# A change to a kernel

A Trainium2 kernel in Tile for eight cores. Each change is traced through the code before it is run; then its result is given, and at the end why.

## The inputs

From the reference program:

~~~python
kernel_name = 'mk_conv_attn_hybrid_d2_conv_nchw512_r2_1d8b85'
~~~

The reference program's inputs, by name, type and shape, before any split over the cores:

~~~text
x: bfloat16 [8, 256, 32, 32]
L0_conv_gn_w: bfloat16 [256]
L0_conv_gn_b: bfloat16 [256]
L0_conv_w_qkv: bfloat16 [768, 256]
L0_conv_b_qkv: bfloat16 [768]
L0_conv_w_proj: bfloat16 [256, 256]
L0_conv_b_proj: bfloat16 [256]
L1_attn_Wqk: bfloat16 [256, 512]
L1_attn_bqk: bfloat16 [512]
L1_attn_lepe_w: bfloat16 [256, 1, 3]
L1_attn_lepe_b: bfloat16 [256]
L1_ffn_fc1_w: bfloat16 [1024, 256]
L1_ffn_fc1_b: bfloat16 [1024]
L1_ffn_fc2_w: bfloat16 [128, 1024]
L1_ffn_fc2_b: bfloat16 [128]
~~~

## The kernel

This version passes the check below.

~~~python
import contextlib
import math
import numpy as np
import ml_dtypes
from concourse import bass, mybir
from concourse.libnrt import (
    TRN2_NUM_CORES_PER_NODE,
    PhysicalAddress,
    get_dma_mask_from_physical,
    logical_to_physical_core_id,
)
BF = mybir.dt.bfloat16
F32 = mybir.dt.float32
ACT = mybir.ActivationFunctionType
ALU = mybir.AluOpType
AX = mybir.AxisListType
def input_shard_spec():
    return {"x": (("core_a", "core_b", "hbm"), None, None, None)}
def _consts():
    p = np.arange(128)
    parts = {}
    parts["ident"] = np.eye(128)
    parts["gn"] = (p[:, None] // 8 == p[None, :] // 8) / 8.0
    c = np.eye(256) - 1.0 / 256
    parts["cen"] = np.concatenate([c[:128], c[128:]], axis=1)
    n, m = 128, 256
    pos = np.linspace(0.0, 1.0, m, dtype=np.float32) * np.float32(n - 1)
    i0 = np.clip(np.floor(pos).astype(np.int32), 0, n - 2)
    w = pos - i0
    g = np.zeros((m, n))
    ch = np.arange(m)
    for cp in range(m):
        g[cp, i0[cp]] += 0.5 * (1 - w[cp])
        g[cp, i0[cp] + 1] += 0.5 * w[cp]
    parts["g"] = np.concatenate([g[:128], g[128:]], axis=1)
    ll = 1.0 * (ch[:, None] // 2 == p[None, :])
    parts["ll"] = np.concatenate([ll[:128], ll[128:]], axis=1)
    parts["e"] = 0.5 * (ch[None, :] // 2 == p[:, None])
    parts["pair"] = -0.25 * (p[:, None] // 2 == p[None, :] // 2)
    parts["mask"] = 1.0 * (p[:, None] // 32 == p[None, :] // 32)
    parts["e4"] = 1.0 * ((p[:, None] == p[None, :] // 32))
    rot = np.zeros((128, 128))
    for d in range(128):
        if d % 32 < 16:
            rot[d, d + 16] = -1.0
        else:
            rot[d, d - 16] = 1.0
    parts["rot"] = rot
    parts["rott"] = rot.T
    inv = 1.0 / 10000.0 ** (np.arange(0, 32, 2) / 32.0)
    t = np.arange(1024)
    ang = t[:, None] * inv[None, :]
    parts["cosc"] = np.cos(ang).T[p % 16]
    parts["sinc"] = np.sin(ang).T[p % 16]
    parts["cost"] = np.cos(ang).reshape(8, 128, 16).transpose(1, 0, 2).reshape(128, 128)
    parts["sint"] = np.sin(ang).reshape(8, 128, 16).transpose(1, 0, 2).reshape(128, 128)
    parts = {k: parts[k] for k in ["ident", "gn", "mask", "e4"] + [k for k in parts if k not in ("ident", "gn", "mask", "e4")]}
    off = 0
    cols = {}
    for k, v in parts.items():
        cols[k] = (off, v.shape[1])
        off += v.shape[1]
    arr = np.concatenate([v.astype(np.float32) for v in parts.values()], axis=1)
    return np.ascontiguousarray(arr.astype(ml_dtypes.bfloat16)), cols
def kernel(tc, ins, outs):
    nc = tc.nc
    out = outs[0]
    arr, cols = _consts()
    cdram = nc.inline_tensor(arr, name="hyb_consts")
    scale = 1.0 / math.sqrt(32.0)
    with (
        tc.sbuf_pool(name="const", bufs=1) as cp,
        tc.sbuf_pool(name="big", bufs=1) as bp,
        tc.sbuf_pool(name="work", bufs=2) as wp,
    ):
        stages = contextlib.ExitStack()
        def banks(name):
            stages.close()
            pp = stages.enter_context(tc.psum_pool(name=name, bufs=1))
            return lambda nm, tag="b": pp.tile([128, 512], F32, name=nm, tag=tag, bufs=7 if tag == "b" else 1)
        ps = banks("ps0")
        res = bp.tile([128, 2, 2, 512], BF, name="res")
        obuf = bp.tile([128, 2, 8, 2, 512], BF, name="obuf")
        EN = mybir.EngineType
        xs = bp.tile([128, 2, 1024], BF, name="xs", tag="sh_xs")
        xin = ins["x"][0].rearrange("(m p) h w -> p m (h w)", p=128)
        cst = cp.tile([128, arr.shape[1]], BF, name="cst")
        wq = bp.tile([128, 6, 256], BF, name="wq")
        st = cp.tile([16, 128], BF, name="st")
        two = lambda k: ins[k].rearrange("(a b) -> a b", b=128)
        bqkv = ins["L0_conv_b_qkv"].rearrange("(g h w) -> g h w", g=2, w=96)
        st3 = st[:].rearrange("r (h w) -> r h w", w=32)
        early = cols["cen"][0]
        nc.sync.dma_start(out=xs[:, 0, :], in_=xin[:, 0, :])
        nc.scalar.dma_start(out=xs[:, 1, :], in_=xin[:, 1, :])
        nc.sync.dma_start(out=cst[:, :early], in_=cdram[:, :early])
        nc.scalar.dma_start(out=st[0:2, :], in_=two("L0_conv_gn_w"))
        nc.sync.dma_start(out=wq[:], in_=ins["L0_conv_w_qkv"].rearrange("(b p) c -> p b c", p=128))
        nc.scalar.dma_start(out=st[2:4, :], in_=two("L0_conv_gn_b"))
        nc.scalar.preload_act_table_set("natural_log_exp_and_others")
        for g in range(2):
            nc.gpsimd.dma_start(out=st3[4 + g:5 + g], in_=bqkv[g:g + 1, :, 0:32])
            nc.gpsimd.dma_start(out=st3[6 + g:7 + g], in_=bqkv[g:g + 1, :, 32:64])
        bv = cp.tile([128, 256], BF, name="bv")
        nc.vector.memset(bv[:], 0.0)
        nc.gpsimd.dma_start(
            out=bv[0:1, :].rearrange("p (h w) -> p h w", w=32),
            in_=ins["L0_conv_b_qkv"].rearrange("(o h w) -> o h w", o=1, w=96)[:, :, 64:96],
        )
        nc.sync.dma_start(out=st[8:10, :], in_=two("L0_conv_b_proj"))
        nc.sync.dma_start(out=st[10:12, :], in_=two("L1_attn_lepe_b"))
        nc.sync.dma_start(out=st[12:13, :], in_=two("L1_ffn_fc2_b"))
        ones = cp.tile([128, 512], BF, name="ones")
        nc.vector.memset(ones[:], 1.0)
        onem = cp.tile([128, 128], BF, name="onem")
        nc.vector.memset(onem[:], 1.0 / 256)
        onek = cp.tile([128, 128], BF, name="onek")
        nc.vector.memset(onek[:], 1.0 / 1024)
        epsc = cp.tile([128, 3], F32, name="epsc")
        nc.vector.memset(epsc[:, 0:2], 1e-5)
        nc.vector.memset(epsc[:, 2:3], 1e-6)
        bk = cp.tile([128, 512], BF, name="bk")
        nc.vector.memset(bk[:], 0.0)
        def C(name, a=0, b=None):
            o, n = cols[name]
            return cst[:, o + a:o + (n if b is None else b)]
        ident = C("ident")
        mm = nc.tensor.matmul
        def evac(eng, out, in_):
            (nc.scalar.copy if eng is nc.scalar else eng.tensor_copy)(out=out, in_=in_)
        order = contextlib.ExitStack()
        order.enter_context(tc.manual_schedule(engines={EN.PE, EN.Activation, EN.DVE}))
        def warm_up(n):
            for _ in range(n):
                mm(warm, lhsT=ones[:, 0:128], rhs=ones[:], start=True, stop=True)
        warm = ps("warm", "w")[:]
        warm_up(9)
        gnf = cp.tile([128, 128], F32, name="gnf")
        nc.scalar.copy(out=gnf[:], in_=C("gn"))
        wT = bp.tile([128, 2, 3, 256], BF, name="wT")
        for k in range(2):
            for g in range(2):
                wtp = ps("wtp")
                for b in range(3):
                    mm(wtp[:, b * 128:(b + 1) * 128], lhsT=wq[:, 3 * g + b, k * 128:(k + 1) * 128], rhs=ident, start=True, stop=True)
                nc.scalar.copy(out=wT[:, k, :, g * 128:(g + 1) * 128].rearrange("p j (h w) -> p j h w", w=32), in_=wtp[:, 0:384].rearrange("p (h j w) -> p j h w", j=3, w=32))
        s6 = wp.tile([128, 2, 2, 6], F32, name="s6", bufs=1)
        mv = wp.tile([128, 2, 2], F32, name="mv", bufs=1)
        for m in range(2):
            for h in range(2):
                nc.vector.bn_stats(out=s6[:, m, h, :], in_=xs[:, m, h * 512:(h + 1) * 512])
            nc.vector.bn_aggr(out=mv[:, m, :], in_=s6[:, m, :, :].rearrange("p a b -> p (a b)"))
            nc.vector.scalar_tensor_tensor(out=mv[:, m, 1:2], in0=mv[:, m, 0:1], scalar=mv[:, m, 0:1], in1=mv[:, m, 1:2], op0=ALU.mult, op1=ALU.add)
        gp, cps = ps("gp"), ps("cps")
        mm(gp[:, 0:4], lhsT=gnf[:], rhs=mv[:].rearrange("p a b -> p (a b)"), start=True, stop=True)
        mm(cps[:, 0:13], lhsT=st[0:13, :], rhs=ident[0:13, 0:13], start=True, stop=True)
        gs = wp.tile([128, 2, 2], F32, name="gs", bufs=1)
        gv = wp.tile([128, 2], F32, name="gv", bufs=1)
        col = cp.tile([128, 24], F32, name="col")
        gA = wp.tile([128, 2], F32, name="gA", bufs=1)
        gB = wp.tile([128, 2], F32, name="gB", bufs=1)
        nc.vector.tensor_copy(out=gs[:].rearrange("p a b -> p (a b)"), in_=gp[:, 0:4])
        nc.vector.tensor_mul(out=gv[:], in0=gs[:, :, 0], in1=gs[:, :, 0])
        nc.vector.tensor_sub(out=gv[:], in0=gs[:, :, 1], in1=gv[:])
        nc.scalar.activation(out=gv[:], in_=gv[:], func=ACT.Ln, bias=epsc[:, 0:1])
        nc.scalar.activation(out=gv[:], in_=gv[:], func=ACT.Exp, scale=-0.5)
        nc.vector.tensor_copy(out=col[:, 0:13], in_=cps[:, 0:13])
        nc.vector.tensor_mul(out=gA[:], in0=gv[:], in1=col[:, 0:2])
        nc.vector.tensor_mul(out=gB[:], in0=gs[:, :, 0], in1=gA[:])
        nc.vector.tensor_sub(out=gB[:], in0=col[:, 2:4], in1=gB[:])
        xn = bp.tile([128, 2, 1024], BF, name="xn", tag="sh_xn")
        for m in range(2):
            nc.vector.tensor_scalar(out=xn[:, m, :], in0=xs[:, m, :], scalar1=gA[:, m:m + 1], scalar2=gB[:, m:m + 1], op0=ALU.mult, op1=ALU.add)
        warm_up(10)
        wpj = bp.tile([128, 2, 256], BF, name="wpj")
        wqk = bp.tile([128, 2, 512], BF, name="wqk")
        f1 = bp.tile([128, 8, 256], BF, name="f1", tag="sh_f1")
        f2 = bp.tile([128, 1024], BF, name="f2")
        lw = cp.tile([2, 384], BF, name="lw")
        st2 = cp.tile([8, 128], BF, name="st2")
        nc.sync.dma_start(out=cst[:, early:], in_=cdram[:, early:])
        nc.sync.dma_start(out=wpj[:], in_=ins["L0_conv_w_proj"].rearrange("(b p) c -> p b c", p=128))
        nc.sync.dma_start(out=f1[:], in_=ins["L1_ffn_fc1_w"].rearrange("(b p) c -> p b c", p=128))
        nc.sync.dma_start(out=f2[:], in_=ins["L1_ffn_fc2_w"][:, :])
        nc.sync.dma_start(out=lw[:], in_=ins["L1_attn_lepe_w"].rearrange("(a b) o k -> a (b o k)", a=2))
        nc.sync.dma_start(out=st2[:], in_=two("L1_ffn_fc1_b"))
        nc.sync.dma_start(out=bk[0:1, :], in_=ins["L1_attn_bqk"].rearrange("(o c) -> o c", o=1))
        nc.sync.dma_start(out=wqk[:], in_=ins["L1_attn_Wqk"].rearrange("(b p) c -> p b c", p=128))
        xb = bp.tile([128, 2, 1024], BF, name="xb")
        xbl = bp.tile([128, 2, 1024], BF, name="xbl")
        qk = bp.tile([128, 2, 2, 1024], BF, name="qk", tag="sh_qk")
        kz = [bp.tile([128, 4, 1024], BF, name="kz", tag="sh_kz%d" % g) for g in range(2)]
        for g in range(2):
            nc.gpsimd.memset(kz[g][:], 0.0)
        vt = bp.tile([128, 8, 256], BF, name="vt", tag="sh_vt")
        fac = cp.tile([128, 2], F32, name="fac")
        flag = cp.tile([4, 2], BF, name="flag")
        H = [slice(0, 512), slice(512, 1024)]
        def proj(p, j, g, h):
            for k in range(2):
                mm(p, lhsT=wT[:, k, j, g * 128:(g + 1) * 128], rhs=xn[:, k, H[h]], start=(k == 0), stop=(k == 1))
        def proj_evac(eng, p, j, g, sl):
            bias = col[:, 4 + 2 * j + g:5 + 2 * j + g]
            if eng is nc.scalar:
                nc.scalar.activation(out=qk[:, j, g, sl], in_=p, func=ACT.Identity, bias=bias)
            else:
                nc.vector.tensor_scalar(out=qk[:, j, g, sl], in0=p, scalar1=bias, scalar2=scale if j == 0 else 1.0, op0=ALU.add, op1=ALU.mult)
        def proj_v(tt, p=None):
            p = psa("pv", tt % 2) if p is None else p
            for t in range(2):
                sl = p[:, t * 256:(t + 1) * 256]
                tok = (tt * 2 + t) * 128
                for k in range(2):
                    mm(sl, lhsT=xn[:, k, tok:tok + 128], rhs=wT[:, k, 2, :], start=(k == 0), stop=False)
                mm(sl, lhsT=ones[:, 0:128], rhs=bv[:], start=False, stop=True)
            return p
        def proj_v_evac(tt, p):
            nc.scalar.copy(out=vt[:, tt * 2:tt * 2 + 2, :], in_=p[:].rearrange("p (t c) -> p t c", c=256))
        class Bound:
            def __init__(self, g):
                self.g = g
            def squares(self):
                self.x2 = []
                for j in range(2):
                    x2 = wp.tile([128, 1024], BF, name="x2", tag="sq")
                    if self.g == 0:
                        nc.scalar.activation(out=x2[:], in_=qk[:, j, self.g, :], func=ACT.Square)
                    else:
                        nc.vector.tensor_mul(out=x2[:], in0=qk[:, j, self.g, :], in1=qk[:, j, self.g, :])
                    self.x2.append(x2)
            def norms(self):
                self.p = p = psa("nn", 0) if self.g == 0 else ps("nn")
                for j in range(2):
                    for b in range(8):
                        mm(p[:, (j * 8 + b) * 4:(j * 8 + b) * 4 + 4], lhsT=self.x2[j][:, b * 128:(b + 1) * 128], rhs=C("mask")[:, 0:128:32], start=True, stop=True)
            def max1(self):
                self.n8 = wp.tile([128, 2, 4], BF, name="n8")
                nc.vector.tensor_reduce(out=self.n8[:], in_=self.p[:, 0:64].rearrange("p (j b h) -> p j h b", j=2, b=8), axis=AX.X, op=ALU.max)
            def turn(self):
                for j in range(2):
                    mm(self.p[0:4, 64 + j * 128:64 + (j + 1) * 128], lhsT=self.n8[:, j, :], rhs=ident, start=True, stop=True)
            def max2(self):
                g = self.g
                n2 = wp.tile([4, 4], F32, name="n2")
                self.f4 = wp.tile([4, 1], BF, name="f4")
                nc.vector.tensor_reduce(out=n2[:, 0:2], in_=self.p[0:4, 64:320].rearrange("p (j t) -> p j t", j=2), axis=AX.X, op=ALU.max)
                nc.vector.tensor_scalar(out=n2[:, 2:3], in0=n2[:, 0:1], scalar1=n2[:, 1:2], scalar2=4096.0 / 6084.0, op0=ALU.mult, op1=ALU.mult)
                nc.vector.tensor_scalar(out=n2[:, 3:4], in0=n2[:, 2:3], scalar1=4096.0, scalar2=1.0, op0=ALU.max, op1=ALU.mult)
                nc.vector.reciprocal(out=n2[:, 3:4], in_=n2[:, 3:4])
                nc.vector.tensor_scalar(out=self.f4[:], in0=n2[:, 3:4], scalar1=4096.0, scalar2=1.0, op0=ALU.mult, op1=ALU.mult)
                nc.vector.tensor_scalar(out=flag[:, g:g + 1], in0=n2[:, 2:3], scalar1=4096.0, scalar2=1.0, op0=ALU.is_gt, op1=ALU.mult)
            def spread(self):
                mm(self.p[:, 400:401], lhsT=C("e4")[0:4, :], rhs=self.f4[:], start=True, stop=True)
            def apply(self):
                g = self.g
                nc.vector.tensor_copy(out=fac[:, g:g + 1], in_=self.p[:, 400:401])
                for sl in (slice(0, 256), slice(256, 1024)) if g == 0 else (slice(0, 1024),):
                    for hh in range(4):
                        r = slice(32 * hh, 32 * hh + 32)
                        nc.vector.tensor_scalar(out=kz[g][r, hh, sl], in0=qk[r, 1, g, sl], scalar1=fac[r, g:g + 1], scalar2=1.0, op0=ALU.mult, op1=ALU.mult)
        a_sb = bp.tile([128, 2, 1024], BF, name="a_sb")
        def scores(ksrc, g, js, hh):
            s = ps("sc")
            r = slice(32 * hh, 32 * hh + 32)
            for h in range(2):
                mm(s[:, H[h]], lhsT=ksrc[r, js], rhs=qk[r, 0, g, H[h]], start=True, stop=True)
            return s
        def scores_z(g, js, hh):
            s = ps("sc")
            for h in range(2):
                mm(s[:, H[h]], lhsT=kz[g][:, hh, js], rhs=qk[:, 0, g, H[h]], start=True, stop=True)
            return s
        def blk():
            e4 = wp.tile([128, 4, 1024], BF, name="e4", bufs=3)
            z4 = wp.tile([128, 4], F32, name="z4", bufs=4)
            rz = wp.tile([128, 4], F32, name="rz", bufs=4)
            return e4, z4, rz
        def expo(b, hh, s, bias=None, accum=False):
            kw = {}
            if bias is not None:
                kw["bias"] = bias
            if accum:
                kw["accum_out"] = b[1][:, hh:hh + 1]
            nc.scalar.activation(out=b[0][:, hh, :], in_=s[:], func=ACT.Exp, **kw)
        def row_max(nm, hh, s):
            nc.vector.tensor_reduce(out=nm[:, hh:hh + 1], in_=s[:], axis=AX.X, op=ALU.max, negate=True)
        def tree(b):
            h1 = wp.tile([128, 4, 512], BF, name="h1", tag="w4", bufs=3)
            nc.vector.tensor_add(out=h1[:], in0=b[0][:, :, 0:512], in1=b[0][:, :, 512:1024])
            nc.vector.tensor_add(out=h1[:, :, 0:256], in0=h1[:, :, 0:256], in1=h1[:, :, 256:512])
            nc.vector.tensor_add(out=h1[:, :, 0:128], in0=h1[:, :, 0:128], in1=h1[:, :, 128:256])
            nc.vector.tensor_reduce(out=b[1][:], in_=h1[:, :, 0:128], axis=AX.X, op=ALU.add)
        def norm_v(b, g, js):
            nc.vector.reciprocal(out=b[2][:], in_=b[1][:])
            vn = wp.tile([128, 4, 32], BF, name="vn", bufs=4)
            nc.vector.tensor_tensor(out=vn[:], in0=vt[:, js, g * 128:(g + 1) * 128].rearrange("p o (h w) -> p (o h) w", w=32), in1=b[2][:].unsqueeze(2).to_broadcast([128, 4, 32]), op=ALU.mult)
            return vn
        def weigh(pa, b, vn, first, last):
            for h in range(2):
                for hh in range(4):
                    mm(pa[h][32 * hh:32 * hh + 32, :], lhsT=vn[:, hh, :], rhs=b[0][:, hh, H[h]], start=first, stop=last, tile_position=(0, 32 * hh), skip_group_check=True)
        wpT = bp.tile([128, 2, 512], BF, name="wpT")
        f1t = bp.tile([128, 2, 1024], BF, name="f1t", tag="sh_f1t")
        f1e = bp.tile([128, 1024], BF, name="f1e")
        w2t = bp.tile([128, 8, 128], BF, name="w2t")
        dg = cp.tile([128, 3, 2, 128], BF, name="dg")
        gb = cp.tile([128, 8], F32, name="gb")
        xbc = bp.tile([128, 2, 1024], BF, name="xbc")
        flagi = cp.tile([1, 1], mybir.dt.int32, name="flagi")
        def prep_x():
            for m in range(2):
                nc.gpsimd.tensor_scalar(out=xb[:, m, :], in0=xs[:, m, :], scalar1=col[:, 8 + m:9 + m], scalar2=1.0, op0=ALU.add, op1=ALU.mult)
            for m in range(2):
                nc.gpsimd.tensor_scalar(out=xbl[:, m, :], in0=xb[:, m, :], scalar1=col[:, 10 + m:11 + m], scalar2=1.0, op0=ALU.add, op1=ALU.mult)
        def prep_small():
            p = ps("smp")
            lw3 = lw[:].rearrange("a (b k) -> a b k", k=3)
            for j in range(3):
                mm(p[:, 2 * j:2 + 2 * j], lhsT=lw3[:, :, j], rhs=ident[0:2, 0:2], start=True, stop=True)
            mm(p[:, 8:16], lhsT=st2[:], rhs=ident[0:8, 0:8], start=True, stop=True)
            mm(p[0:1, 600:602], lhsT=ones[0:4, 0:1], rhs=flag[:], start=True, stop=True)
            yield
            nc.vector.tensor_copy(out=col[:, 13:19], in_=p[:, 0:6])
            nc.vector.tensor_copy(out=gb[:], in_=p[:, 8:16])
            fl = wp.tile([1, 1], F32, name="fl", bufs=1)
            nc.vector.tensor_reduce(out=fl[:], in_=p[0:1, 600:602], axis=AX.X, op=ALU.add)
            nc.vector.tensor_copy(out=flagi[:], in_=fl[:])
            for j in range(3):
                for m in range(2):
                    nc.gpsimd.tensor_scalar(out=dg[:, j, m, :], in0=ident, scalar1=col[:, 13 + 2 * j + m:14 + 2 * j + m], scalar2=1.0, op0=ALU.mult, op1=ALU.mult)
        def prep_wp(k):
            p = ps("wpp")
            for kk in range(2):
                mm(p[:, 512:768], lhsT=wpj[:, kk, k * 128:(k + 1) * 128], rhs=C("cen", kk * 256, kk * 256 + 256), start=(kk == 0), stop=(kk == 1))
            for kk in range(2):
                mm(p[:, kk * 128:(kk + 1) * 128], lhsT=wpj[:, kk, k * 128:(k + 1) * 128], rhs=ident, start=True, stop=True)
            yield
            nc.vector.tensor_copy(out=wpT[:, k, :].rearrange("p (a b) -> p a b", a=2), in_=p[:].rearrange("p (a b) -> p a b", a=2)[:, :, 0:256])
        def prep_f1t(k):
            p = ps("f1p")
            for b in range(8):
                mm(p[:, b * 128:(b + 1) * 128], lhsT=f1[:, b, k * 128:(k + 1) * 128], rhs=ident, start=True, stop=True)
            yield
            nc.vector.tensor_copy(out=f1t[:, k, :], in_=p[:])
        def prep_f1e():
            p = ps("f1ep")
            for h in range(2):
                for k in range(2):
                    mm(p[:, H[h]], lhsT=C("g", k * 128, k * 128 + 128), rhs=f1t[:, k, H[h]], start=(k == 0), stop=(k == 1))
            yield
            nc.vector.tensor_copy(out=f1e[:], in_=p[:])
        def prep_w2t():
            p = ps("w2p")
            for b in range(8):
                mm(p[:, b * 128:(b + 1) * 128], lhsT=f2[:, b * 128:(b + 1) * 128], rhs=ident, start=True, stop=True)
            yield
            nc.vector.tensor_copy(out=w2t[:].rearrange("p b c -> p (b c)"), in_=p[:])
        def prep_xbc(m):
            p = ps("xbcp")
            for h in range(2):
                for k in range(2):
                    mm(p[:, h * 512:(h + 1) * 512], lhsT=C("cen", k * 256 + m * 128, k * 256 + m * 128 + 128), rhs=xb[:, k, h * 512:(h + 1) * 512], start=(k == 0), stop=(k == 1))
            yield
            nc.vector.tensor_copy(out=xbc[:, m, :], in_=p[:])
        y1 = bp.tile([128, 2, 1026], BF, name="y1")
        nc.gpsimd.memset(y1[:, :, 0:1], 0.0)
        nc.gpsimd.memset(y1[:, :, 1025:1026], 0.0)
        for h in range(2):
            for j in range(2):
                p = ps("pqk")
                proj(p[:], j, 0, h)
                proj_evac((nc.vector, nc.scalar)[j], p[:], j, 0, H[h])
        stages.close()
        pp = stages.enter_context(tc.psum_pool(name="ps1", bufs=1))
        ps = lambda nm: pp.tile([128, 1024], F32, name=nm, tag="s", bufs=3)
        psa = lambda nm, h: pp.tile([128, 512], F32, name=nm, tag="a%d" % h, bufs=1)
        k0 = qk[:, 1, 0, :]
        B0, B1 = Bound(0), Bound(1)
        b = blk()
        nm = wp.tile([128, 4], F32, name="nm", bufs=2)
        js = slice(0, 128)
        s = [scores(k0, 0, js, hh) for hh in range(3)]
        B0.squares()
        row_max(nm, 0, s[0])
        expo(b, 0, s[0], nm[:, 0:1], True)
        B0.norms()
        row_max(nm, 1, s[1])
        expo(b, 1, s[1], nm[:, 1:2], True)
        B0.max1()
        B0.turn()
        s.append(scores(k0, 0, js, 3))
        row_max(nm, 2, s[2])
        expo(b, 2, s[2], nm[:, 2:3], True)
        B0.max2()
        pv = proj_v(1)
        B0.spread()
        row_max(nm, 3, s[3])
        expo(b, 3, s[3], nm[:, 3:4], True)
        B0.apply()
        proj_v_evac(1, pv)
        prep_x()
        def proj1(j):
            p = ps("pqk1")
            for h in range(2):
                proj(p[:, H[h]], j, 1, h)
            yield
            proj_evac(nc.vector, p[:], j, 1, slice(0, 1024))
            if j == 1:
                B1.squares()
        def v0():
            p = proj_v(0)
            yield
            proj_v_evac(0, p)
        def v23():
            p = ps("pv2")
            proj_v(2, p[:, 0:512])
            proj_v(3, p[:, 512:1024])
            yield
            nc.vector.tensor_copy(out=vt[:, 4:8, :], in_=p[:].rearrange("p (t c) -> p t c", c=256))
        def bound1():
            B1.norms()
            yield
            B1.max1()
            B1.turn()
            B1.max2()
            B1.spread()
            B1.apply()
        side = {
            1: [v23()], 2: [proj1(0)], 3: [proj1(1)], 4: [bound1()], 5: [prep_small()], 6: [prep_wp(0)],
            7: [prep_wp(1)], 8: [prep_f1t(0), prep_f1t(1)], 9: [prep_xbc(0)], 10: [prep_xbc(1)],
            11: [prep_f1e()], 12: [prep_w2t()],
        }
        acc_steps = (0, 3, 6, 9, 15)
        blks = {0: b}
        vns = {}
        pas = {}
        waiting = []
        def av(i):
            g, j = divmod(i, 8)
            if j == 0:
                pas[g] = [psa("pa", h) for h in range(2)]
            weigh(pas[g], blks.pop(i), vns.pop(i), j == 0, j == 7)
        def vnorm(i):
            if i not in acc_steps:
                tree(blks[i])
            vns[i] = norm_v(blks[i], i // 8, slice(i % 8, i % 8 + 1))
        for i in range(1, 16):
            g, j = divmod(i, 8)
            b = blks[i] = blk()
            js = slice(j * 128, (j + 1) * 128)
            s = [scores_z(g, js, hh) for hh in range(2)]
            if i == 1:
                pv = v0()
                next(pv)
                next(pv, None)
            for fn in waiting:
                next(fn, None)
            waiting = side.get(i, [])
            vnorm(i - 1)
            for hh in range(2):
                expo(b, hh, s[hh], accum=i in acc_steps)
            if i >= 2:
                av(i - 2)
                if i == 9:
                    for h in range(2):
                        nc.vector.tensor_copy(out=a_sb[:, 0, H[h]], in_=pas[0][h][:])
            for hh in (2, 3):
                s1 = scores_z(g, js, hh)
                expo(b, hh, s1, accum=i in acc_steps)
            for fn in waiting:
                next(fn)
        warm = ps("warm")[:, 0:512]
        warm_up(5)
        av(14)
        warm_up(4)
        vnorm(15)
        av(15)
        for h in range(2):
            evac((nc.vector, nc.scalar)[h], a_sb[:, 1, H[h]], pas[1][h][:])
        order.close()
        bad = nc.values_load(flagi[0:1, 0:1], min_val=0, max_val=256)
        with tc.If(bad > 0):
            for g in range(2):
                acc = wp.tile([128, 1024], F32, name="acc", tag="w4", bufs=3)
                nc.vector.memset(acc[:], 0.0)
                with tc.For_i(0, 8) as j:
                    b = blk()
                    nm = wp.tile([128, 4], F32, name="nm", bufs=2)
                    kb = wp.tile([128, 128], BF, name="kb", bufs=2)
                    nc.vector.tensor_copy(out=kb[:], in_=qk[:, 1, g, bass.ds(j * 128, 128)])
                    for hh in range(4):
                        s1 = scores(kb, g, slice(0, 128), hh)
                        row_max(nm, hh, s1)
                        expo(b, hh, s1, nm[:, hh:hh + 1], True)
                    pa = [psa("pax", h) for h in range(2)]
                    weigh(pa, b, norm_v(b, g, bass.ds(j, 1)), True, True)
                    for h in range(2):
                        nc.vector.tensor_add(out=acc[:, H[h]], in0=acc[:, H[h]], in1=pa[h][:])
                nc.vector.tensor_copy(out=a_sb[:, g, :], in_=acc[:])
        ps = banks("ps2")
        order = contextlib.ExitStack()
        order.enter_context(tc.manual_schedule(engines={EN.PE, EN.Activation, EN.DVE, EN.Pool}))
        qcs = bp.tile([128, 2, 2, 1024], BF, name="qcs", tag="sh_qk")
        qc, qs_ = qcs[:, 0], qcs[:, 1]
        kv_ = bp.tile([128, 2, 8, 256], BF, name="kv_", tag="sh_kz0")
        kt, vv = kv_[:, 0], kv_[:, 1]
        qu = bp.tile([128, 2, 2, 1024], BF, name="qu", tag="sh_kz1")
        qn, uu = qu[:, 0], qu[:, 1]
        kc = bp.tile([128, 8, 256], BF, name="kc", tag="sh_f1")
        ks = bp.tile([128, 8, 256], BF, name="ks", tag="sh_f1t")
        t2 = bp.tile([128, 2, 1024], BF, name="t2", tag="sh_xn")
        w2 = bp.tile([128, 2, 1024], BF, name="w2", tag="sh_xs")
        sp = bp.tile([128, 2, 512], BF, name="sp")
        M12 = wp.tile([128, 2, 2, 128], BF, name="M12", bufs=1)
        bd = wp.tile([128, 2, 128], BF, name="bd", bufs=1)
        ab = wp.tile([128, 2, 2, 128], BF, name="ab", bufs=1)
        mask = C("mask")
        maskk = wp.tile([128, 128], BF, name="maskk", bufs=1)
        nc.gpsimd.tensor_scalar(out=maskk[:], in0=mask, scalar1=1.0 / 1024, scalar2=1.0, op0=ALU.mult, op1=ALU.mult)
        N = range(2)
        warm = ps("warm", "w")[:]
        f32h = lambda nm: wp.tile([128, 512], F32, name=nm, tag="f32h", bufs=6)
        bfh = lambda nm: wp.tile([128, 512], BF, name=nm, tag="bfh", bufs=6)
        def square(pc):
            sq = bfh("sq")
            nc.scalar.activation(out=sq[:], in_=pc[:], func=ACT.Square)
            return sq
        def variance(sq):
            pv = ps("pvar")
            for m in N:
                mm(pv[:], lhsT=onem[:], rhs=sq[m][:], start=(m == 0), stop=(m == 1))
            return pv
        def rstd(pv):
            rs = f32h("rs")
            nc.scalar.activation(out=rs[:], in_=pv[:], func=ACT.Ln, bias=epsc[:, 0:1])
            nc.scalar.activation(out=rs[:], in_=rs[:], func=ACT.Exp, scale=-0.5)
            return rs
        def scaled(dst, pc, rs):
            nc.vector.tensor_tensor(out=dst, in0=pc[:], in1=rs[:], op=ALU.mult)
        def elu_exp(src):
            u, e = f32h("u"), bfh("eu")
            nc.scalar.activation(out=u[:], in_=src[:], func=ACT.Relu, scale=-1.0)
            nc.scalar.activation(out=e[:], in_=u[:], func=ACT.Exp, scale=-1.0)
            return e
        def elu1(dst, src, e):
            nc.vector.scalar_tensor_tensor(out=dst, in0=src[:], scalar=1.0, in1=e[:], op0=ALU.add, op1=ALU.max)
        def centred(n, m):
            pc = ps("pc")
            mm(pc[:], lhsT=ident, rhs=xbc[:, m, H[n]], start=True, stop=False)
            for k in N:
                mm(pc[:], lhsT=wpT[:, k, 256 + m * 128:256 + m * 128 + 128], rhs=a_sb[:, k, H[n]], start=False, stop=(k == 1))
            return pc
        def keys(b):
            pk = ps("pk")
            for t in N:
                tok = 1 + b * 256 + t * 128
                o = pk[:, t * 256:(t + 1) * 256]
                for k in N:
                    mm(o, lhsT=y1[:, k, tok:tok + 128], rhs=wqk[:, k, 256:512], start=(k == 0), stop=False)
                mm(o, lhsT=ones[:, 0:128], rhs=bk[:, 256:512], start=False, stop=True)
            return pk
        def values(b):
            pv = ps("pvv")
            for t in N:
                tok = 1 + b * 256 + t * 128
                for k in N:
                    mm(pv[:, t * 256 + k * 128:t * 256 + (k + 1) * 128], lhsT=y1[:, k, tok:tok + 128], rhs=ident, start=True, stop=True)
            return pv
        def flat(t, b):
            return t[:, 2 * b:2 * b + 2, :].rearrange("p t c -> p (t c)")
        def queries(n, m):
            pq = ps("pq")
            for k in N:
                mm(pq[:], lhsT=wqk[:, k, m * 128:(m + 1) * 128], rhs=y1[:, k, 1 + n * 512:513 + n * 512], start=(k == 0), stop=False)
            mm(pq[:], lhsT=bk[:, m * 128:(m + 1) * 128], rhs=ones[:], start=False, stop=True)
            return pq
        def rope_k(eng, dst, b, table):
            t2_ = slice(b * 2, b * 2 + 2)
            tab = C(table, b * 32, b * 32 + 32).rearrange("p (t w) -> p t w", w=16).unsqueeze(2).to_broadcast([128, 2, 16, 16])
            eng.tensor_mul(out=dst[:, t2_, :].rearrange("p t (h w) -> p t h w", w=16), in0=kt[:, t2_, :].rearrange("p t (h w) -> p t h w", w=16), in1=tab)
        def rope_q(eng, dst, n, m, table):
            eng.tensor_mul(out=dst[:, m, H[n]], in0=qn[:, m, H[n]], in1=C(table, n * 512, n * 512 + 512))
        def resid(n, m):
            pu = ps("pu")
            for k in N:
                mm(pu[:], lhsT=wpT[:, k, m * 128:m * 128 + 128], rhs=a_sb[:, k, H[n]], start=(k == 0), stop=False)
            for j in range(3):
                mm(pu[:], lhsT=dg[:, j, m, :], rhs=y1[:, m, n * 512 + j:n * 512 + j + 512], start=False, stop=(j == 2))
            return pu
        def resid_evac(n, m, pu):
            nc.vector.tensor_tensor(out=uu[:, m, H[n]], in0=pu[:], in1=xbl[:, m, H[n]], op=ALU.add)
        def y1s(n):
            return [y1[:, m, 1 + n * 512:513 + n * 512] for m in N]
        pc = [[None] * 2, [None] * 2]
        sq = [[None] * 2, [None] * 2]
        for m in N:
            pc[0][m] = centred(0, m)
            sq[0][m] = square(pc[0][m])
        pc[1][0] = centred(1, 0)
        sq[1][0] = square(pc[1][0])
        pv0 = variance(sq[0])
        rs0 = rstd(pv0)
        pc[1][1] = centred(1, 1)
        sq[1][1] = square(pc[1][1])
        warm_up(2)
        pv1 = variance(sq[1])
        for m in N:
            scaled(y1s(0)[m], pc[0][m], rs0)
        rs1 = rstd(pv1)
        for m in N:
            scaled(y1s(1)[m], pc[1][m], rs1)
        lls = [bfh("lls") for _ in N]
        hg = wp.tile([128, 2, 8, 256], BF, name="hg", tag="e4", bufs=3)
        def denom(n, m):
            pd = ps("pd")
            mm(pd[:], lhsT=bd[:, m, :], rhs=qn[:, m, H[n]], start=True, stop=True)
            zl, zb = f32h("zl"), bfh("zb")
            nc.scalar.activation(out=zl[:], in_=pd[:], func=ACT.Ln, bias=epsc[:, 2:3])
            nc.scalar.activation(out=zb[:], in_=zl[:], func=ACT.Exp, scale=-1.0)
            return zb
        def linear(n, m):
            pt = ps("pt")
            mm(pt[:], lhsT=M12[:, m, 0, :], rhs=qc[:, m, H[n]], start=True, stop=False)
            mm(pt[:], lhsT=M12[:, m, 1, :], rhs=qs_[:, m, H[n]], start=False, stop=True)
            return pt
        def add_linear(n, m, pt, zb):
            t2n = t2[:, m, H[n]]
            nc.vector.tensor_tensor(out=t2n, in0=pt[:], in1=zb[:], op=ALU.mult)
            nc.vector.tensor_add(out=t2n, in0=t2n, in1=uu[:, m, H[n]])
        def centred2(n, m):
            pc = ps("pc2")
            for k in N:
                mm(pc[:], lhsT=C("cen", k * 256 + m * 128, k * 256 + m * 128 + 128), rhs=t2[:, k, H[n]], start=(k == 0), stop=(k == 1))
            return pc
        def ln2_out(n, pcs, rs):
            y2 = [bfh("y2") for _ in N]
            for m in N:
                scaled(y2[m][:], pcs[m], rs)
                y2p = y2[m][:].rearrange("p (i two) -> p i two", two=2)
                nc.vector.tensor_add(out=sp[:, m, n * 256:(n + 1) * 256], in0=y2p[:, :, 0], in1=y2p[:, :, 1])
            return y2
        def low(n):
            p = ps("pll")
            for k in N:
                mm(p[:, 0:256], lhsT=C("ll", k * 128, k * 128 + 128), rhs=sp[:, k, n * 256:(n + 1) * 256], start=(k == 0), stop=(k == 1))
            nc.vector.tensor_copy(out=lls[n][:, 0:256], in_=p[:, 0:256])
        def plus(n, y2):
            for m in N:
                nc.vector.tensor_add(out=w2[:, m, H[n]], in0=t2[:, m, H[n]], in1=y2[m][:])
        pq = [[None] * 2, [None] * 2]
        eq = [[None] * 2, [None] * 2]
        pvv = [None] * 4
        def copy_v(b):
            nc.scalar.copy(out=flat(vv, b), in_=pvv[b][:])
        def query(n, m):
            pq[n][m] = queries(n, m)
            eq[n][m] = elu_exp(pq[n][m])
        def query_out(n, m):
            elu1(qn[:, m, H[n]], pq[n][m], eq[n][m])
        for b in range(4):
            pk = keys(b)
            ek = elu_exp(pk)
            pvv[b] = values(b)
            if b:
                copy_v(b - 1)
            elu1(flat(kt, b), pk, ek)
            rope_k(nc.vector, kc, b, "cost")
            rope_k(nc.gpsimd if b < 2 else nc.vector, ks, b, "sint")
        query(0, 0)
        copy_v(3)
        query(0, 1)
        pkm = ps("pkm")
        for m in N:
            ms = slice(m * 128, (m + 1) * 128)
            for t in range(8):
                mm(pkm[:, ms], lhsT=kt[:, t, ms], rhs=onek[:], start=(t == 0), stop=(t == 7))
        nc.vector.tensor_mul(out=bd[:], in0=pkm[:, 0:256].rearrange("p (m c) -> p m c", m=2), in1=mask.unsqueeze(1).to_broadcast([128, 2, 128]))
        pkv = ps("pkv")
        for m in N:
            ms = slice(m * 128, (m + 1) * 128)
            for i, l in enumerate((kc, ks)):
                for t in range(8):
                    mm(pkv[:, m * 256 + i * 128:m * 256 + (i + 1) * 128], lhsT=l[:, t, ms], rhs=vv[:, t, ms], start=(t == 0), stop=(t == 7))
        query_out(0, 0)
        rope_q(nc.gpsimd, qs_, 0, 0, "sinc")
        zb0 = [denom(0, 0), None]
        query_out(0, 1)
        zb0[1] = denom(0, 1)
        nc.vector.tensor_mul(out=ab[:].rearrange("p m i c -> p (m i) c"), in0=pkv[:].rearrange("p (a c) -> p a c", c=128), in1=maskk[:].unsqueeze(1).to_broadcast([128, 4, 128]))
        rope_q(nc.vector, qc, 0, 0, "cosc")
        rope_q(nc.vector, qc, 0, 1, "cosc")
        rope_q(nc.vector, qs_, 0, 1, "sinc")
        pm = ps("pm")
        for m in N:
            o = pm[:, m * 256:m * 256 + 128]
            mm(o, lhsT=ident, rhs=ab[:, m, 0, :], start=True, stop=False)
            mm(o, lhsT=C("rott"), rhs=ab[:, m, 1, :], start=False, stop=True)
            o = pm[:, m * 256 + 128:m * 256 + 256]
            mm(o, lhsT=C("rot"), rhs=ab[:, m, 0, :], start=True, stop=False)
            mm(o, lhsT=ident, rhs=ab[:, m, 1, :], start=False, stop=True)
        query(1, 0)
        nc.vector.tensor_copy(out=M12[:].rearrange("p m a b -> p (m a b)"), in_=pm[:])
        pu0 = [resid(0, m) for m in N]
        query(1, 1)
        for m in N:
            resid_evac(0, m, pu0[m])
        pt0 = [linear(0, m) for m in N]
        for m in N:
            add_linear(0, m, pt0[m], zb0[m])
        query_out(1, 0)
        query_out(1, 1)
        pc2 = [[centred2(0, m) for m in N], None]
        sq0 = [square(pc2[0][m]) for m in N]
        zb1 = [denom(1, 0), None]
        pv0 = variance(sq0)
        rs0 = rstd(pv0)
        zb1[1] = denom(1, 1)
        for m in N:
            rope_q(nc.vector, qc, 1, m, "cosc")
            rope_q(nc.vector, qs_, 1, m, "sinc")
        pu1 = [resid(1, m) for m in N]
        pt1 = [linear(1, m) for m in N]
        for m in N:
            resid_evac(1, m, pu1[m])
        y20 = ln2_out(0, pc2[0], rs0)
        for m in N:
            add_linear(1, m, pt1[m], zb1[m])
        low(0)
        pc2[1] = [centred2(1, m) for m in N]
        sq1 = [square(pc2[1][m]) for m in N]
        pv1 = variance(sq1)
        rs1 = rstd(pv1)
        nc.scalar.preload_act_table_set("gelu_and_others")
        plus(0, y20)
        y21 = ln2_out(1, pc2[1], rs1)
        pos = [None, None]
        def fc1(n, bb):
            p = ps("ph")
            mm(p[:, 0:256], lhsT=f1e[:, bb * 128:(bb + 1) * 128], rhs=lls[n][:, 0:256], start=True, stop=True)
            nc.scalar.activation(out=hg[:, n, bb, :], in_=p[:, 0:256], func=ACT.Gelu, bias=gb[:, bb:bb + 1])
        def fc2(n, bb):
            if bb == 0:
                pos[n] = ps("po")
            mm(pos[n][:, 0:256], lhsT=w2t[:, bb, :], rhs=hg[:, n, bb, :], start=(bb == 0), stop=(bb == 7))
        def finish(n):
            lo = bfh("lo")
            nc.vector.tensor_scalar(out=lo[:, 0:256], in0=pos[n][:, 0:256], scalar1=col[:, 12:13], scalar2=1.0, op0=ALU.add, op1=ALU.mult)
            for m in N:
                p = ps("pex")
                mm(p[:, 0:256], lhsT=C("pair"), rhs=sp[:, m, n * 256:(n + 1) * 256], start=True, stop=False)
                mm(p[:, 0:256], lhsT=C("e", m * 128, m * 128 + 128), rhs=lo[:, 0:256], start=False, stop=True)
                nc.vector.tensor_tensor(
                    out=res[:, n, m, :].rearrange("p (i two) -> p i two", two=2),
                    in0=p[:, 0:256].unsqueeze(2).to_broadcast([128, 256, 2]),
                    in1=w2[:, m, H[n]].rearrange("p (i two) -> p i two", two=2),
                    op=ALU.add,
                )
        for bb in range(4):
            fc1(0, bb)
        low(1)
        for bb in range(4, 8):
            fc1(0, bb)
            fc2(0, bb - 4)
        plus(1, y21)
        for bb in range(4):
            fc1(1, bb)
            fc2(0, bb + 4)
        finish(0)
        for bb in range(4, 8):
            fc1(1, bb)
            fc2(1, bb - 4)
        for bb in range(4, 8):
            fc2(1, bb)
        finish(1)
        order.close()
        stages.close()
        ov = out.rearrange("r (m p) h w -> p r m (h w)", p=128)
        with tc.collective(replica_groups=[list(range(8))], shared_outs=[obuf[:]], sems=14) as cc:
            for arm in tc.SwitchCoreId([mybir.EngineType.Pool, mybir.EngineType.SP], n=TRN2_NUM_CORES_PER_NODE):
                me = arm.logical % 8
                node = arm.node_id_4
                root = logical_to_physical_core_id(arm.logical - me, node)
                pa = PhysicalAddress.from_phys(root, node_id=node)
                mask_ = get_dma_mask_from_physical(arm.pa.phys, root)
                if not me:
                    cc.wait_entry_barrier(synchronizes=[obuf[:]])
                for n in range(2):
                    if me:
                        cc.remote_dma(
                            obuf[:, n, me].rearrange("p m c -> p (m c)"),
                            res[:, n].rearrange("p m c -> p (m c)"),
                            remote_sem=cc.sems[n * 7 + me - 1], pid=pa.pnc, routing_id=pa.rid, dma_engine_mask=mask_,
                        )
                    else:
                        nc.sync.dma_start(out=ov[:, 0, :, H[n]], in_=res[:, n])
                        for r in range(1, 8):
                            sender = logical_to_physical_core_id(arm.logical + r, node)
                            inc = bin(get_dma_mask_from_physical(sender, root)).count("1")
                            cc.wait_inc(cc.sems[n * 7 + r - 1], inc, acquire=[obuf[:, n, r]])
                            nc.sync.dma_start(out=ov[:, r, :, H[n]], in_=obuf[:, n, r])
~~~

## The check

Each version is built for the chip and then run in the instruction-level simulator with its race detector on. The run must end, and the outputs must be finite and agree with the reference within bounds. A version can fail by a data race, a semaphore race, a deadlock, NaN or inf, wrong values, a read of memory that it has not written, or a refusal by the build. The simulator fills memory that was never written with NaN and refuses most reads of bytes that still belong to an earlier tile. Tile gives a tile its slot at its first write; tiles of one tag take their slots in the order in which the code first writes them, while other ready work may be reordered; a deadlock over slots is found when the kernel is built. The race detector takes semaphore waits and drains, with what follows from them, as order. Queue order serves between TensorE's matmuls and transposes, except in the row-tile case below; on another engine it does not order a compute instruction's write after an earlier compute instruction's read, whatever the distance. It also counts as data races, when nothing orders them, two engines on one PSUM bank and 32-partition quadrant, reads included; two matmuls from different row tiles of one tiling mode into one bank and quadrant; and two Pool instructions in which different Q7 cores both read or both write the same 16 partitions, the cores being counted from each operand's start partition. A wait on an engine's compute instruction covers its earlier compute instructions. Most reads of SBUF or PSUM bytes last written under another tensor's name are refused, padding included.

## Change 1, to the kernel above

~~~diff
--- before.py
+++ after.py
@@ -426,9 +426,8 @@
             B1.spread()
             B1.apply()
         side = {
-            1: [v23()], 2: [proj1(0)], 3: [proj1(1)], 4: [bound1()], 5: [prep_small()], 6: [prep_wp(0)],
-            7: [prep_wp(1)], 8: [prep_f1t(0), prep_f1t(1)], 9: [prep_xbc(0)], 10: [prep_xbc(1)],
-            11: [prep_f1e()], 12: [prep_w2t()],
+            1: [v23()], 2: [proj1(0)], 3: [proj1(1)], 4: [bound1()], 5: [prep_small()], 6: [prep_wp(0)], 7: [prep_wp(1)],
+            8: [prep_f1t(0)], 9: [prep_f1t(1)], 10: [prep_xbc(0)], 11: [prep_xbc(1)], 12: [prep_f1e()], 13: [prep_w2t()],
         }
         acc_steps = (0, 3, 6, 9, 15)
         blks = {0: b}
@@ -449,16 +448,18 @@
             b = blks[i] = blk()
             js = slice(j * 128, (j + 1) * 128)
             s = [scores_z(g, js, hh) for hh in range(2)]
+            for fn in waiting:
+                next(fn, None)
+            waiting = side.get(i, [])
+            if i > 1:
+                vnorm(i - 1)
+            for hh in range(2):
+                expo(b, hh, s[hh], accum=i in acc_steps)
             if i == 1:
                 pv = v0()
                 next(pv)
                 next(pv, None)
-            for fn in waiting:
-                next(fn, None)
-            waiting = side.get(i, [])
-            vnorm(i - 1)
-            for hh in range(2):
-                expo(b, hh, s[hh], accum=i in acc_steps)
+                vnorm(0)
             if i >= 2:
                 av(i - 2)
                 if i == 9:
@@ -657,35 +658,41 @@
             eq[n][m] = elu_exp(pq[n][m])
         def query_out(n, m):
             elu1(qn[:, m, H[n]], pq[n][m], eq[n][m])
+        pu0 = [None, None]
         for b in range(4):
             pk = keys(b)
             ek = elu_exp(pk)
             pvv[b] = values(b)
             if b:
                 copy_v(b - 1)
+            if b >= 2:
+                pu0[b - 2] = resid(0, b - 2)
             elu1(flat(kt, b), pk, ek)
             rope_k(nc.vector, kc, b, "cost")
             rope_k(nc.gpsimd if b < 2 else nc.vector, ks, b, "sint")
+            if b == 2:
+                resid_evac(0, 0, pu0[0])
         query(0, 0)
         copy_v(3)
         query(0, 1)
+        query(1, 0)
         pkm = ps("pkm")
         for m in N:
             ms = slice(m * 128, (m + 1) * 128)
             for t in range(8):
                 mm(pkm[:, ms], lhsT=kt[:, t, ms], rhs=onek[:], start=(t == 0), stop=(t == 7))
+        resid_evac(0, 1, pu0[1])
         nc.vector.tensor_mul(out=bd[:], in0=pkm[:, 0:256].rearrange("p (m c) -> p m c", m=2), in1=mask.unsqueeze(1).to_broadcast([128, 2, 128]))
+        query_out(0, 0)
+        rope_q(nc.gpsimd, qs_, 0, 0, "sinc")
         pkv = ps("pkv")
         for m in N:
             ms = slice(m * 128, (m + 1) * 128)
             for i, l in enumerate((kc, ks)):
                 for t in range(8):
                     mm(pkv[:, m * 256 + i * 128:m * 256 + (i + 1) * 128], lhsT=l[:, t, ms], rhs=vv[:, t, ms], start=(t == 0), stop=(t == 7))
-        query_out(0, 0)
-        rope_q(nc.gpsimd, qs_, 0, 0, "sinc")
-        zb0 = [denom(0, 0), None]
         query_out(0, 1)
-        zb0[1] = denom(0, 1)
+        zb0 = [denom(0, m) for m in N]
         nc.vector.tensor_mul(out=ab[:].rearrange("p m i c -> p (m i) c"), in0=pkv[:].rearrange("p (a c) -> p a c", c=128), in1=maskk[:].unsqueeze(1).to_broadcast([128, 4, 128]))
         rope_q(nc.vector, qc, 0, 0, "cosc")
         rope_q(nc.vector, qc, 0, 1, "cosc")
@@ -698,41 +705,34 @@
             o = pm[:, m * 256 + 128:m * 256 + 256]
             mm(o, lhsT=C("rot"), rhs=ab[:, m, 0, :], start=True, stop=False)
             mm(o, lhsT=ident, rhs=ab[:, m, 1, :], start=False, stop=True)
-        query(1, 0)
         nc.vector.tensor_copy(out=M12[:].rearrange("p m a b -> p (m a b)"), in_=pm[:])
-        pu0 = [resid(0, m) for m in N]
         query(1, 1)
-        for m in N:
-            resid_evac(0, m, pu0[m])
         pt0 = [linear(0, m) for m in N]
         for m in N:
             add_linear(0, m, pt0[m], zb0[m])
+        pu1 = [resid(1, 0), None]
         query_out(1, 0)
-        query_out(1, 1)
+        rope_q(nc.gpsimd, qs_, 1, 0, "sinc")
         pc2 = [[centred2(0, m) for m in N], None]
         sq0 = [square(pc2[0][m]) for m in N]
+        query_out(1, 1)
+        rope_q(nc.gpsimd, qs_, 1, 1, "sinc")
         zb1 = [denom(1, 0), None]
         pv0 = variance(sq0)
         rs0 = rstd(pv0)
         zb1[1] = denom(1, 1)
+        pu1[1] = resid(1, 1)
         for m in N:
             rope_q(nc.vector, qc, 1, m, "cosc")
-            rope_q(nc.vector, qs_, 1, m, "sinc")
-        pu1 = [resid(1, m) for m in N]
+        for m in N:
+            resid_evac(1, m, pu1[m])
         pt1 = [linear(1, m) for m in N]
-        for m in N:
-            resid_evac(1, m, pu1[m])
+        warm_up(4)
         y20 = ln2_out(0, pc2[0], rs0)
+        nc.scalar.preload_act_table_set("gelu_and_others")
+        low(0)
         for m in N:
             add_linear(1, m, pt1[m], zb1[m])
-        low(0)
-        pc2[1] = [centred2(1, m) for m in N]
-        sq1 = [square(pc2[1][m]) for m in N]
-        pv1 = variance(sq1)
-        rs1 = rstd(pv1)
-        nc.scalar.preload_act_table_set("gelu_and_others")
-        plus(0, y20)
-        y21 = ln2_out(1, pc2[1], rs1)
         pos = [None, None]
         def fc1(n, bb):
             p = ps("ph")
@@ -757,18 +757,29 @@
                 )
         for bb in range(4):
             fc1(0, bb)
-        low(1)
+        plus(0, y20)
+        pc2[1] = []
         for bb in range(4, 8):
             fc1(0, bb)
             fc2(0, bb - 4)
+            if bb in (5, 6):
+                pc2[1].append(centred2(1, bb - 5))
+        sq1 = [square(pc2[1][m]) for m in N]
+        for bb in range(4, 8):
+            fc2(0, bb)
+        nc.scalar.preload_act_table_set("natural_log_exp_and_others")
+        pv1 = variance(sq1)
+        rs1 = rstd(pv1)
+        nc.scalar.preload_act_table_set("gelu_and_others")
+        finish(0)
+        warm_up(10)
+        y21 = ln2_out(1, pc2[1], rs1)
+        low(1)
         plus(1, y21)
-        for bb in range(4):
+        for bb in range(8):
             fc1(1, bb)
-            fc2(0, bb + 4)
-        finish(0)
-        for bb in range(4, 8):
-            fc1(1, bb)
-            fc2(1, bb - 4)
+            if bb >= 4:
+                fc2(1, bb - 4)
         for bb in range(4, 8):
             fc2(1, bb)
         finish(1)
~~~

### Trace

**Step 1. The diff by hunk.**
- `side`: `prep_f1t(1)` moves to step 9. `prep_xbc`, `prep_f1e` and `prep_w2t` each move one step later, ending at 13. Touches tag `s` (three two-bank slots).
- Main loop: `v0()` and `vnorm(0)` move behind the first two `expo` calls of i = 1. Touches tag `a0`, `vt`, `rz`, `vn`.
- Key loop: `resid(0, m)` moves to b = 2, 3 and `resid_evac(0, 0)` to b = 2. `query(1, 0)`, `resid_evac(0, 1)` and `query_out(0, 0)` move; both denominators follow `query_out(0, 1)`. Touches PSUM tag `b` (7 slots), `bfh`, `f32h`, and `qu` (tag `sh_kz1`).
- Middle: `resid(1, m)` moves earlier, `qs_` of half 1 moves to Pool, `warm_up(4)` is added, the gelu preload and `low(0)` precede `add_linear(1, m)`.
- Tail: `plus(0)`, the second LN2, `finish(0)` and the FFN are interleaved, with two more table preloads and `warm_up(10)`.

**Step 2. `side`.** Does every generator still get both halves, with data present? The first half runs at the end of step i, the second after the two scores of step i + 1. `prep_w2t` starts at 13 and evacuates at 14, inside `range(1, 16)`. `prep_f1t(1)` starts at 9 and evacuates at 10; `prep_f1e` reads `f1t` at the end of 12. `xbc` is complete at 12 and first read in `centred`. Tag `s`: one pending generator tile plus two scores is three slots, where step 8 used to leave two pending tiles. At i = 9 the old form filled slots harder than the new one. All data precede their reads.

**Step 3. `v0` at i = 1.** Is `vt[:, 0:1]` written before `norm_v` reads it? `if i > 1: vnorm(i - 1)` skips the early call, and `vnorm(0)` follows `next(pv, None)`, which issues `proj_v_evac(0, p)`. So the write is traced first and Tile orders ScalarE to VectorE. `psa("pv", 0)` needs `a0`, last held by B0's `nn`; its last reader is `fac`'s copy in `B0.apply()`, already issued and in front of anything that depends on this matmul. At i = 2, `pas[0]` takes `a0` after the ScalarE copy. Step 0 is in `acc_steps`, so `z4` comes from the accumulator, not a tree. At i = 15 the order is as before. No unwritten read arises.

**Step 4. Early `resid(0, m)`.** Which columns of `y1` does it read? `n * 512 + j + 512` with j = 2 ends at column 513, which belongs to half 1. `scaled(y1s(1)[m], ...)` is traced before the loop, and column 0 is the Pool memset. `dg`, `wpT`, `a_sb`, `xbl` were finished in the earlier phase. `resid_evac` writes `uu`, now the first write of `qu`, whose slot held `kz[1]`; the readers of `kz[1]` are the `scores_z` matmuls, long issued. `qn` is still written by `elu1` before `denom`, `rope_q` read it.

**Step 5. PSUM tag `b`.** Manual order makes a slot cycle the real danger, so live tiles are counted in code order.
- b = 3: `pk3`, `pvv2`, `pvv3`, then `pu0[1]` after `copy_v(2)`: at most four.
- At `pkm`: `pu0[1]`, `pq00`, `pq01`, `pq10`, `pkm`: five.
- At `pkv`: `pq01`, `pq10`, `pkv`: three, since `query_out(0, 0)` precedes.
- At `pt0`: `pq10`, `pq11`, two `pt`: four.
- At `centred2(0, ·)`: `pq11`, `pu1[0]`, two `pc2`: four.
- At `pu1[1]`: two `pc2`, two `pu1`, as each `pd` and the variance were consumed. At `pt1`: two `pc2` and two `pt1` once the evacuations are issued.
- Tail: `po`, two `pc2`, and one `ph` or a variance: four.

Even with slots taken strictly in rotation, each tile waits on the one seven earlier: `pt1[0]` on `pu1[0]` (`resid_evac(1, 0)`), `pt1[1]` on `pc2[0][0]` (`ln2_out(0)`, issued without need of `pt1`), and `low(1)`'s tile on `pc2[1][0]` (`ln2_out(1)`). None closes a cycle.

**Step 6. `bfh` and `f32h`, six each.** First-write order: four `sq`, `ek0`–`ek3`, `eq00`, `eq01`, `eq10`, `zb00`, `zb01`, `eq11`, two `sq0`, `zb10`, `zb11`, two `y20`, `lls0`, two `sq1`, `lo0`, two `y21`, `lls1`, `lo1`. The tile six places earlier in each case:
- `zb10` waits on `eq10`, read by `query_out(1, 0)` earlier.
- `zb11` waits on `zb00`, read by `add_linear(0, 0)`.
- `y20[1]` waits on `eq11`, read by `query_out(1, 1)`.
- `sq1[1]` and `lo0` wait on `zb10`, `zb11`, read by `add_linear(1, ·)`.
- `y21` waits on `y20`, read by `plus(0, y20)`.
- `lls1` waits on `lls0`, read by the eight `fc1(0, ·)`.

The peak is `zb10`, `zb11`, `y20` twice and `lls0`, five. In `f32h`, each `u` and `zl` dies at the next ScalarE instruction, and each `rs` at its scaling. Every wait points backward.

**Step 7. Pool ropes.** Is `rope_q(nc.gpsimd, qs_, 1, m, "sinc")` legal? Operands `qn`, `cst` and `qs_` are SBUF at start partition 0 over 128 partitions, so each Q7 core stays on its own 16; the Trainium skill's GPSIMD page bars PSUM, and no operand is there. `query_out(1, m)` precedes, and `linear(1, m)` follows. `qc` of half 1 is written by VectorE before it too.

**Step 8. Middle and tail data.** `add_linear(1, m)` reads `uu` after `resid_evac(1, m)`, and `centred2(1, ·)` comes after it at bb = 5, 6. `fc2(0, ·)` runs 0–3 then 4–7, start at 0 and stop at 7, while other matmuls use other banks. `finish(0)` follows `plus(0, y20)` and `pos[0]`'s stop. `fc1(1, ·)` follows `low(1)`; `fc2(1, ·)` covers 0–7; `finish(1)` follows `plus(1, y21)`. `pc2[1] = []` becomes a two-entry list before `square`.

**Step 9. Tables and warm-ups.** Does any function run under a wrong set? `denom(1, 1)` and `rs0` precede the first gelu preload. `Square` on `pc2[1]` runs with the gelu set active. The Trainium skill's ScalarE page says cheap functions fill every set and that a back-end pass inserts a load wherever one is needed; its filler list does not name Square, a small doubt. `rs1`'s Ln and Exp follow the natural-log preload, and Gelu follows the third. The warm matmuls write their own `w` bank in TensorE order, from initialised `ones`, unread by anyone.

**Step 10. Weighing.** No certain fault was found. The riskiest new access is `norm_v`'s read of `vt` at i = 1, closed by `next(pv, None)` before `vnorm(0)`; the next is the slot pressure from `pu1` and `pc2`, closed by the count in step 5. The residual doubts are Square under the gelu set and builder slot behaviour. The forecast is a pass.

Verdict before the run: it passes the check (chance of passing: 88 in 100).

### Result

The version passed the check.

## Why change 1 passed

A near version read memory that it had not written, or went out of bounds:

~~~text
concourse.bass_interp.WorkerFailure: Worker process crashed during simulation: 1 (exit code 1), 2 (exit code 1), 3 (exit code 1), 4 (exit code 1), 5 (exit code 1), 6 (exit code 1), 7 (exit code 1), 8 (exit code 1)
Worker 1 raised RuntimeError: Attempt to read data for sbuf tensor vt_237 (id: 39) accessed memory that's uninitialized
(The other workers' errors are in this exception's `raised`, and on stderr.)
~~~

From that version to this one:

~~~diff
--- before.py
+++ after.py
@@ -452,5 +452,6 @@
                 next(fn, None)
             waiting = side.get(i, [])
-            vnorm(i - 1)
+            if i > 1:
+                vnorm(i - 1)
             for hh in range(2):
                 expo(b, hh, s[hh], accum=i in acc_steps)
@@ -459,4 +460,5 @@
                 next(pv)
                 next(pv, None)
+                vnorm(0)
             if i >= 2:
                 av(i - 2)
~~~

The easiest break is the first use of `vt`. At i = 1 the change moves `v0()` behind the two `expo` calls, while the passing kernel ran it before `vnorm(i - 1)`. `norm_v` for block 0 reads `vt[:, js, ...]` with `js` = `slice(0, 1)`. Those bytes are written only by `proj_v_evac(0, p)`, which fills `vt[:, 0:2, :]`; `proj_v_evac(1, pv)` has filled only `vt[:, 2:4, :]` by then.

The near version kept `vnorm(i - 1)` unconditional in its old place, so at i = 1 `vnorm(0)` was traced before `v0()`. Tile orders accesses by what the code has traced, so no earlier write existed for the read to wait on. The message names exactly that: "sbuf tensor vt_237" with "uninitialized" memory.

The differing lines are the cure: `if i > 1:` skips the early call, and `vnorm(0)` now follows `next(pv, None)`, which issues the copy. From i = 2 on the order is safe: block 1 reads the same copied `vt[:, 0:2, :]`, and blocks 2 and 3 read what was copied before the loop. The rule comes from the check's text and the message: most reads of memory never written fail, and this one does.

The trace in hindsight. The forecast was right. Step 3 decided it: it named the skipped early call, the issuing `next(pv, None)` and the read that follows, the very point where the near version failed. One claim of step 5 is false: that no cycle closes even with slots taken strictly in rotation. `pt0[0]` is seven places after `pq10`, with `pkm`, `pkv`, two `pd`, `pm` and `pq11` between. The last reader of `pq10` is `query_out(1, 0)`, which VectorE's manual order puts behind `add_linear(0, 0)`, the reader of `pt0[0]`, so strict rotation would deadlock there. The live count is what holds: at most four of the seven slots are in use at `pt0`, and Tile takes slots from a free pool. The places that steps 5 and 6 do name recount correctly: `pt1[0]` is seven places after `pu1[0]`, `low(1)`'s tile seven after `pc2[1][0]`, and `lls1` six after `lls0`. The result settles the open doubt on slot behaviour, since the version built and ran. The doubt on Square under the gelu set is settled for the simulator only; the chip was not run.

To carry over. When a producer call is moved later inside a loop, check the first trip for a consumer left in its old place: in Tile a read traced before its only write has nothing to wait for.
